# A change to a kernel

A Trainium2 kernel in raw Bass. Each change is traced through the code before it is run; then its result is given, and at the end why.

## The inputs

From the reference program:

~~~python
kernel_name = 'mk_adaln_d1_jaxref_r8_86e2e6'
~~~

The reference program's inputs, by name, type and shape:

~~~text
L0_attn_x: float32 [8, 256, 128]
L0_attn_time_decay: float32 [128]
L0_attn_time_first: float32 [128]
L0_attn_time_shift: float32 [1, 1, 128]
L0_attn_Wk: float32 [128, 128]
L0_attn_Wv: float32 [128, 128]
L0_attn_Wr: float32 [128, 128]
L0_attn_Wck: float32 [128, 512]
L0_attn_Wcv: float32 [512, 128]
L0_attn_Wcr: float32 [128, 128]
L0_attn_ln1_g: float32 [128]
L0_attn_ln1_b: float32 [128]
L0_attn_ln2_g: float32 [128]
L0_attn_ln2_b: float32 [128]
L0_ffn_w_gate: float32 [128, 8]
L0_ffn_w1: float32 [8, 128, 256]
L0_ffn_w3: float32 [8, 128, 256]
L0_ffn_w2: float32 [8, 256, 128]
L0_c: float32 [8, 128]
L0_wmod: float32 [128, 768]
~~~

## The kernel

This version passes the check below. Parts that the changes do not touch are left out, as marked.

~~~python
from contextlib import ExitStack
import concourse.bass as bass
from concourse import mybir
F32 = mybir.dt.float32
I32 = mybir.dt.int32
U32 = mybir.dt.uint32
ALU = mybir.AluOpType
ACT = mybir.ActivationFunctionType
AX_X = mybir.AxisListType.X
RMAX = bass.bass_isa.ReduceOp.max
P = 128
LN_EPS = 1e-5
MIN_GATE = 0.25
PP_START = -1e38
R_CAP = 2.0 ** 60
K_SAFE = 12.0
W_SAFE = 16.0
class Steps:
    def __init__(self, sem, names):
        self.sem, self.per = sem, len(names)
        self.at = {n: i + 1 for i, n in enumerate(names)}
        self.now = 0
    def value(self, group, name):
        return group * self.per + self.at[name]
    def step(self, name):
        assert self.at[name] == self.now % self.per + 1, name
        self.now += 1
        return 1
def first(g):
    return isinstance(g, int) and g == 0
def adaln_rwkv_moe(nc, x, time_decay, time_first, time_shift, Wk, Wv, Wr, Wck, Wcv, Wcr,
                   ln1_g, ln1_b, ln2_g, ln2_b, w_gate, w1, w3, w2, c, wmod, out):
    B, T, C = x.shape
    E, _, HID = w1.shape
    assert C == P and P % B == 0
    TS = P // B
    NT = T // TS
    GT = 2
    NG = NT // GT
    GS = GT * TS
    GN = GT * P
    N = B * T
    QT = 4
    NQ = NT // QT
# ... lines 45 to 52 stand in the diff
        def pb(name):
            return ctx.enter_context(nc.psum_tensor(name, [P, 512], F32))
        def sem(name):
            return ctx.enter_context(nc.semaphore(name))
        def steps(name, names):
            return Steps(sem(name), names)
        X = sb("X", [P, NT, C])
        H = sb("H", [P, NT, C])
        HSh = sb("HSh", [P, B + N])
        K = sb("K", [P, N])
        V = sb("V", [P, N])
        SR = sb("SR", [P, N])
        Q = sb("Q", [P, N])
        YS = sb("YS", [P, N])
        H3T = sb("H3T", [P, N])
# ... lines 68 to 81 left out
        MOD = sb("MOD", [P, 6, C])
        GSG = sb("GSG", [P, 2, C])
        GAB = sb("GAB", [P, 2, C])
        VEC = sb("VEC", [P, 8])
        w_v, u_v, g1_v, b1_v, g2_v, b2_v, sh_v = (VEC[:, i:i + 1] for i in range(7))
        UE = sb("UE", [P, 2])
# ... lines 88 to 97 left out
        KM = sb("KM", [P, 6])
        KMM = sb("KMM", [P, 1])
        KMA = sb("KMA", [P, 1])
        FLAG = sb("FLAG", [P, 1], I32)
        REC = sb("REC", [P, GS + 1, 6, B])
        RQ, RG, RR_, RBB, RU, RINV = range(6)
        F1 = sb("F1", [P, GS, B])
        F2 = sb("F2", [P, GS, B])
        F2V = sb("F2V", [P, GS, B])
        E1 = sb("E1", [P, GS, B])
        E2 = sb("E2", [P, GS, B])
        EB = sb("EB", [P, GS, B])
        EAA = sb("EAA", [P, GS, B])
        E2V = sb("E2V", [P, GS, B])
        DEN = sb("DEN", [P, GS, B])
        NUM = sb("NUM", [P, GS, B])
        RDEN = sb("RDEN", [P, GS, B])
        YY = sb("YY", [P, GN])
        AA = sb("AA", [P, GS + 1, B])
        ATT = sb("ATT", [P, GN])
        X1 = sb("X1", [P, GT, C])
# ... lines 119 to 139 left out
        WE = sb("WE", [P, GT, E])
        SL = sb("SL", [P, 2, HM * GN])
        HT = sb("HT", [P, 2, HM, GN])
# ... lines 143 to 156 left out
        pH3 = [pb("pH3a"), pb("pH3b")]
        pY = pb("pY")
        pA, pB, pC = pb("pA"), pb("pB"), pb("pC")
        x_first, x_rest = sem("x_first"), sem("x_rest")
        vec_in, c_in, wmod_in, wkvr_in = sem("vec_in"), sem("c_in"), sem("wmod_in"), sem("wkvr_in")
        mix_in, w1_in, w3_in, w2_in = sem("mix_in"), sem("w1_in"), sem("w3_in"), sem("w2_in")
        stored = sem("stored")
        pool_const = steps("pool_const", ["zero", "ident", "rest"])
        mod_act = steps("mod_act", ["silu", "ct"])
        mod_pe = steps("mod_pe", ["ct", "mod"])
        mod_dve = steps("mod_dve", ["copy0", "copy1", "ca", "cb", "sign", "abs", "size", "gate"])
        ln_dve = steps("ln_dve", [("st", n) for n in range(QT)] + [("ag", n) for n in range(QT)] + ["eps"]
                       + [("n", n) for n in range(QT)] + ["scaled", "h"]
                       + [("st2", n) for n in range(QT)] + [("ag2", n) for n in range(QT)] + ["eps2"]
                       + [("n2", n) for n in range(QT)])
        ln_pool = steps("ln_pool", ["rs", "rs2"])
# ... lines 173 to 185 stand in the diff
                                "t1", "xa", ("st3", 0), ("st3", 1), ("ag3", 0), ("ag3", 1), "eps3",
                                ("n3", 0), ("n3", 1),
                                "lg", ("mx", 0), ("mx", 1), ("ix", 0), ("ix", 1), "df", "ixf", "p1", "p2",
                                ("w", 0, 0), ("w", 0, 1), ("w", 1, 0), ("w", 1, 1), "wt"])
        a_pool = steps("a_pool", ["rs", "xg", "xr", "rs3", "hc", "h3"])
        a_act = steps("a_act", ["carry", "hs2", "rr", "re0", "sq0", "re1", "sq1", "h3s", "h3t", "th"])
        e_order = ["h0", "h1", "y0"] + [f"{n}{e + d}" for e in range(1, E - 1) for n, d in (("h", 1), ("y", 0))] \
            + [f"y{E - 1}"]
# ... lines 194 to 200 stand in the diff
        x_tok = x.rearrange("b (j s) c -> s b j c", s=TS)
        out_tok = out.rearrange("b (j s) c -> s b j c", s=TS)
        def row(v):
            return v.rearrange("(p o) -> p o", o=1)
        def cols(g, n=GN):
            return bass.ds(g * n, n)
# ... lines 207 to 212 left out
        def _(sp):
            for n in range(QT):
                sp.dma_start(X[:, n, :], x_tok[:, :, n, :]).then_inc(x_first, 16)
# ... lines 216 to 230 left out
        def _(pool):
            pool.memset(zero[:], 0.0).then_inc(pool_const.sem, pool_const.step("zero"))
            pool.wait_ge(pool_const.sem, pool_const.value(0, "zero"))
            pool.affine_select(out=ident[:], in_=zero[:], compare_op=ALU.not_equal, fill=1.0, base=0,
                                               pattern=[[-1, P]], channel_multiplier=1).then_inc(pool_const.sem, pool_const.step("ident"))
# ... lines 236 to 238 left out
            pool.memset(NHALF[:], -0.5).then_inc(pool_const.sem, pool_const.step("rest"))
            pool.wait_ge(pool_const.sem, pool_const.value(0, "rest"))
            def first_stage(q):
                for k, (eps, rs) in enumerate((("eps", "rs"), ("eps2", "rs2"))):
                    pool.wait_ge(ln_dve.sem, ln_dve.value(q, eps))
                    pool.tensor_tensor(RS[:, k, :], VE[:, k, :], NHALF[:], ALU.pow).then_inc(ln_pool.sem, ln_pool.step(rs))
            first_stage(0)
            with pool.Fori(1, NQ) as q:
                first_stage(q)
            pool.wait_ge(dk_dve.sem, dk_dve.value(0, "max"))
# ... lines 249 to 255 stand in the diff
                pool.tensor_tensor(DEN[:], EB[:], E2[:], ALU.add).then_inc(y_pool.sem, y_pool.step("den"))
            def a_ln2(g):
                pool.wait_ge(a_dve.sem, a_dve.value(g, "eps"))
                pool.tensor_tensor(RS[:, 0, 0:GT], VE[:, 0, 0:GT], NHALF[:, 0:GT], ALU.pow).then_inc(a_pool.sem, a_pool.step("rs"))
            def a_residual(g):
                pool.wait_ge(a_dve.sem, a_dve.value(g, "xa"))
                pool.tensor_tensor(XG[:], XA[:], gate_rows(0), ALU.mult).then_inc(a_pool.sem, a_pool.step("xg"))
                pool.wait_ge(a_pool.sem, a_pool.value(g, "xg"))
                pool.tensor_tensor(X[:, ranks(g), :], XG[:], X[:, ranks(g), :], ALU.add).then_inc(a_pool.sem, a_pool.step("xr"))
            def a_ln3(g):
                pool.wait_ge(a_dve.sem, a_dve.value(g, "eps3"))
# ... lines 267 to 274 left out
            def accumulate(g, e):
# ... lines 276 to 280 left out
                else:
                    pool.wait_ge(e_pool.sem, e_pool.value(g, f"a{e - 1}"))
                    pool.tensor_tensor(ACC[:], ACC[:], YW[:, e % 2], ALU.add).then_inc(e_pool.sem, e_pool.step(f"a{e}"))
            def finish(g):
                pool.wait_ge(e_pool.sem, e_pool.value(g, f"a{E - 1}"))
                pool.tensor_tensor(OG[:], ACC[:], gate_rows(1), ALU.mult).then_inc(e_pool.sem, e_pool.step("og"))
# ... lines 287 to 289 left out
                pool.tensor_tensor(OUT[:], OG[:], X[:, ranks(g), :], ALU.add).then_inc(e_pool.sem, e_pool.step("out"))
# ... lines 291 to 294 left out
            def turn(ya, e_g):
                if ya is not None:
                    y_part(ya)
                for e in range(E):
# ... lines 299 to 311 stand in the diff
                    finish(e_g)
            turn(0, None)
            turn(1, 0)
            with pool.Fori(1, NG - 1) as g:
# ... lines 316 to 318 left out
        def _(act):
# ... lines 320 to 329 left out
            act.wait_ge(mod_pe.sem, mod_pe.value(0, "ct"))
            act.copy(CT[:], pB[:, 0:P]).then_inc(mod_act.sem, mod_act.step("ct"))
            act.wait_ge(vec_in, 16 * 7)
            act.wait_ge(pool_const.sem, pool_const.value(0, "zero"))
            act.activation(HSh[:, 0:B], zero[:, 0:B], ACT.Identity, bias=sh_v).then_inc(shift_set, 1)
            def first_stage(q):
                act.wait_ge(ln_pe.sem, ln_pe.value(q, "t"))
                act.activation(HSh[:, bass.ds(q * QN + B, QN)], pA[:], ACT.Identity, bias=b1_v,
                                           scale=g1_v).then_inc(ln_act.sem, ln_act.step("hs"))
                act.wait_ge(ln_pe.sem, ln_pe.value(q, "k"))
                act.activation(H3T[:, cols(q, QN)], pH1[0][:], ACT.Abs).then_inc(ln_act.sem, ln_act.step("abs_k"))
                act.copy(K[:, cols(q, QN)], pH1[0][:]).then_inc(ln_act.sem, ln_act.step("k"))
                act.wait_ge(ln_pe.sem, ln_pe.value(q, "v"))
                act.copy(V[:, cols(q, QN)], pH3[0][:]).then_inc(ln_act.sem, ln_act.step("v"))
# ... lines 344 to 355 stand in the diff
                with act.Fori(0, T) as t:
                    act.wait_ge(slow_dve, t * 17 + 7)
                    act.activation(sE[:], sD[:], ACT.Exp).then_inc(slow_act, 1)
                    act.wait_ge(slow_dve, t * 17 + 16)
                    act.activation(sL[:], sBB[:], ACT.Ln).then_inc(slow_act, 1)
            def a_hs2(g):
                if not first(g):
                    act.wait_ge(a_pe.sem, a_pe.value(g - 1, "kk1"))
                    act.copy(HS2[:, 0:B], HS2[:, GN:GN + B]).then_inc(a_act.sem, a_act.step("carry"))
                    act.wait_ge(a_act.sem, a_act.value(g, "carry"))
                else:
                    act.activation(HS2[:, 0:B], zero[:, 0:B], ACT.Identity, bias=sh_v) \
                        .then_inc(a_act.sem, a_act.step("carry"))
                act.wait_ge(a_pe.sem, a_pe.value(g, "t_x2"))
                act.activation(HS2[:, B:B + GN], pA[:, 0:GN], ACT.Identity, bias=b2_v, scale=g2_v).then_inc(a_act.sem, a_act.step("hs2"))
            def a_mix(g):
                act.wait_ge(a_pe.sem, a_pe.value(g, "rr"))
                act.activation(RRT[:], pA[:, 0:GN], ACT.Tanh, scale=0.5).then_inc(a_act.sem, a_act.step("rr"))
# ... lines 374 to 380 left out
            def a_h3(g):
                act.wait_ge(a_pe.sem, a_pe.value(g, "t_h3"))
                act.copy(H3S[:], pB[:, 0:GN]).then_inc(a_act.sem, a_act.step("h3s"))
                act.copy(H3T[:, cols(g)], pB[:, 0:GN]).then_inc(a_act.sem, a_act.step("h3t"))
            def a_gate(g):
                act.wait_ge(a_dve.sem, a_dve.value(g, "df"))
# ... lines 387 to 395 stand in the diff
                if e >= 2:
                    act.wait_ge(e_pool.sem, e_pool.value(g, f"a{max(e - 2, 1)}"))
                elif not first(g):
                    act.wait_ge(e_pool.sem, e_pool.value(g - 1, f"a{E - 2 + e}"))
                act.wait_ge(e_pe.sem, e_pe.value(g, f"y{e}"))
                if e == 0:
                    act.wait_ge(e_dve.sem, e_dve.value(g, "we"))
                for t in range(GT):
                    act.activation(YW[:, e % 2, t], pY[:, t * C:(t + 1) * C], ACT.Copy,
                                              scale=WE[:, t, e:e + 1]).then_inc(e_act.sem, e_act.step(f"w{e}.{t}"))
            def turn(ya, e_g):
                if e_g is not None:
                    silu(e_g, 0)
                for e in range(E):
                    if e_g is not None:
                        if e + 1 < E:
# ... lines 412 to 424 stand in the diff
            with act.Fori(1, NG - 1) as g:
                turn(g + 1, g)
            turn(None, NG - 1)
        @block.vector
        def _(dve):
            def wait_apart(semaphore, value):
# ... lines 431 to 451 stand in the diff
                def one(t, n):
# ... lines 453 to 607 stand in the diff
                    dve.wait_ge(a_pool.sem, a_pool.value(g - 1, "hc"))
# ... lines 609 to 682 stand in the diff
                dve.memset(sPP[:], PP_START)
                dve.memset(sAA[:], 0.0)
                dve.memset(sBB[:], 1.0).then_inc(slow_copy, 1)
                dve.wait_ge(slow_copy, 1)
                dve.sem_clear(slow_copy)
                with dve.Fori(0, T) as t:
# ... lines 689 to 712 left out
                    link(dve.tensor_tensor(sT[:, 6], sT[:, 4], sE[:, 1], ALU.add))
                    link(dve.reciprocal(sT[:, 7], sT[:, 6]))
                    link(dve.tensor_tensor(YS[:, cols(t, B)], sT[:, 0], sT[:, 7], ALU.mult))
                    link(dve.tensor_tensor(sBB[:], sT[:, 5], sE[:, 3], ALU.add))
# ... lines 717 to 724 stand in the diff
                general_path()
            turn(1, 0, None)
            turn(2, 1, 0)
            with dve.Fori(1, NG - 2) as g:
# ... lines 729 to 732 left out
        def _(pe):
            pe.wait_ge(pool_const.sem, pool_const.value(0, "ident"))
            pe.wait_ge(mod_act.sem, mod_act.value(0, "silu"))
            pe.transpose(pB[:, 0:P], CS[:], ident[:]).then_inc(mod_pe.sem, mod_pe.step("ct"))
# ... lines 737 to 739 left out
            pe.matmul(pY[:, 0:256], CT[:], WMOD[:, 512:768], start=True, stop=True).then_inc(mod_pe.sem, mod_pe.step("mod"))
            pe.wait_ge(wkvr_in, 48)
            pe.wait_ge(shift_set, 1)
            def first_stage(q):
                if not first(q):
                    pe.wait_ge(ln_act.sem, ln_act.value(q - 1, "r"))
                for n in range(QT):
                    pe.wait_ge(ln_dve.sem, ln_dve.value(q, ("n2", n)))
                    ins = pe.transpose(pA[:, n * P:(n + 1) * P], HN[:, n, :], ident[:])
                ins.then_inc(ln_pe.sem, ln_pe.step("t"))
                pe.wait_ge(ln_act.sem, ln_act.value(q, "hs"))
                for w, p, name in ((WK, pH1[0], "k"), (WV, pH3[0], "v"), (WR, pH1[1], "r")):
                    pe.matmul(p[:], w[:], HSh[:, cols(q, QN)], start=True, stop=True).then_inc(ln_pe.sem, ln_pe.step(name))
# ... lines 753 to 758 left out
            pe.wait_ge(mod_dve.sem, mod_dve.value(0, "copy1"))
# ... lines 760 to 767 left out
                pe.wait_ge(y_dve.sem, y_dve.value(g, "att"))
                to_tokens(g, lambda n: ATT[:, n * P:(n + 1) * P], pA, "t_att")
            def a_x2(g):
                pe.wait_ge(a_dve.sem, a_dve.value(g, ("n", GT - 1)))
                to_tokens(g, lambda n: X2N[:, n, :], pA, "t_x2")
# ... lines 773 to 797 left out
            def a_logits(g):
                pe.wait_ge(a_act.sem, a_act.value(g, "h3s"))
                for n in range(GT):
                    ins = pe.matmul(pC[:, n * E:(n + 1) * E], H3S[:, n * P:(n + 1) * P], WG[:], start=True, stop=True)
                ins.then_inc(a_pe.sem, a_pe.step("logits"))
            def hidden(g, e):
# ... lines 804 to 819 stand in the diff
                    pe.wait_ge(e_act.sem, e_act.value(g - 1, f"w{E - 1}.{GT - 1}"))
                for n in range(GT):
                    for m in range(HM):
# ... lines 823 to 825 left out
            def turn(ya, e_g):
                if e_g is not None:
                    hidden(e_g, 0)
                for e in range(E):
                    if e_g is not None:
                        if e + 1 < E:
# ... lines 832 to 848 stand in the diff
            with pe.Fori(1, NG - 1) as g:
                turn(g + 1, g)
# ... lines 851 to 873 left out
~~~

## The check

Each version is built for the chip and then run in the instruction-level simulator with its race detector on. The run must end, and the outputs must be finite and agree with the reference within bounds. A version can fail by a data race, a semaphore race, a deadlock, NaN or inf, wrong values, a read of memory that it has not written, or a refusal by the build. The simulator fills memory that was never written with NaN and refuses most reads of bytes that still belong to an earlier tile.

## Change 1, to the kernel above

~~~diff
--- before.py
+++ after.py
@@ -45,8 +45,7 @@
     QN = QT * P
     FM = Wck.shape[1] // P
     HM = HID // P
-    STEPS_OF_SLOT = [0, 5, 5, 5, 5, 4, 4, 4]
-    assert sum(STEPS_OF_SLOT) == GS and len(STEPS_OF_SLOT) == E
+    RP = 4
     with ExitStack() as ctx:
         def sb(name, shape, dt=F32):
             return ctx.enter_context(nc.sbuf_tensor(name, shape, dt))
@@ -173,13 +172,13 @@
         ln_pe = steps("ln_pe", ["t", "k", "v", "r"])
         ln_act = steps("ln_act", ["hs", "abs_k", "k", "v", "r"])
         shift_set = sem("shift_set")
-        dk_dve = steps("dk_dve", ["dk", "clip", "km", "wu", "um", "max", "flag"])
-        q_act = steps("q_act", ["u", "iu", "q"])
+        dk_dve = steps("dk_dve", ["dk0", "clip0", "dk", "clip", "km", "wu", "um", "max", "flag"])
+        q_act = steps("q_act", ["u", "iu", "q0", "q"])
         kmax_all = sem("kmax_all")
         wkv = steps("wkv", ["q", "carry"] + [(n, s) for s in range(GS) for n in ("rb", "u", "inv", "g")])
-        wkv_start = steps("wkv_start", ["z", "g", "bb", "inv", "aa"])
-        y_dve = steps("y_dve", ["f1", "f2", "f2v"] + [("aa", b) for b in range(B)]
-                      + ["e1", "e2", "eb", "ea", "carry", "num", "rden", "y", "att"])
+        wkv_start = steps("wkv_start", ["z", "g", "bb", "inv"])
+        y_dve = steps("y_dve", ["f1", "f2", "e1", "e2", "eb", "f2v"] + [("aa", b) for b in range(B)]
+                      + ["ea", "carry", "num"] + [("rden", i) for i in range(RP)] + ["y", "att"])
         y_pool = steps("y_pool", ["e2v", "den"])
         a_pe = steps("a_pe", ["t_att", "t_x2", "rr", "kk0", "kk1", "kv", "t_h3", "logits"])
         a_dve = steps("a_dve", ["x1", ("st", 0), ("st", 1), ("ag", 0), ("ag", 1), "eps", ("n", 0), ("n", 1),
@@ -194,7 +193,7 @@
         e_pe = steps("e_pe", e_order)
         act_order = [n for o in e_order for n in ([f"s{o[1:]}"] if o[0] == "h" else [f"w{o[1:]}.{t}" for t in range(GT)])]
         e_act = steps("e_act", act_order)
-        e_dve = steps("e_dve", ["we"] + [f"m{e}" for e in range(E)])
+        e_dve = steps("e_dve", ["we"] + [f"m{e}.{m}" for e in range(E) for m in range(HM)])
         e_pool = steps("e_pool", [f"a{e}" for e in range(1, E)] + ["og", "out"])
         passed = sem("passed")
         slow_dve, slow_act, slow_copy = sem("slow_dve"), sem("slow_act"), sem("slow_copy")
@@ -249,7 +248,7 @@
             pool.partition_all_reduce(KMA[:], KMM[:], P, RMAX).then_inc(kmax_all, 1)
             def y_part(g):
                 if not first(g):
-                    pool.wait_ge(y_dve.sem, y_dve.value(g - 1, "rden"))
+                    pool.wait_ge(y_dve.sem, y_dve.value(g - 1, ("rden", RP - 1)))
                 pool.wait_ge(y_dve.sem, y_dve.value(g, "e2"))
                 pool.tensor_tensor(E2V[:], E2[:], tile3(V[:, cols(g)]), ALU.mult).then_inc(y_pool.sem, y_pool.step("e2v"))
                 pool.wait_ge(y_dve.sem, y_dve.value(g, "eb"))
@@ -299,13 +298,12 @@
                     if e_g is not None and e >= 2:
                         accumulate(e_g, e - 1)
                     if ya is not None:
-                        if e == 1:
+                        if e == 2:
                             a_ln2(ya)
-                        if e == 4:
+                        if e == 6:
                             a_residual(ya)
-                        if e == 5:
                             a_ln3(ya)
-                        if e == 6:
+                        if e == 7:
                             a_h3(ya)
                 if e_g is not None:
                     accumulate(e_g, E - 1)
@@ -344,12 +342,14 @@
                 act.wait_ge(ln_pe.sem, ln_pe.value(q, "r"))
                 act.activation(SR[:, cols(q, QN)], pH1[1][:], ACT.Tanh, scale=0.5).then_inc(ln_act.sem, ln_act.step("r"))
             first_stage(0)
+            act.activation(UE[:, 0:1], u_v, ACT.Exp).then_inc(q_act.sem, q_act.step("u"))
+            act.activation(UE[:, 1:2], u_v, ACT.Exp, scale=-1.0).then_inc(q_act.sem, q_act.step("iu"))
+            act.wait_ge(dk_dve.sem, dk_dve.value(0, "clip0"))
+            act.activation(Q[:, 0:GN], YS[:, 0:GN], ACT.Exp, bias=w_v).then_inc(q_act.sem, q_act.step("q0"))
             with act.Fori(1, NQ) as q:
                 first_stage(q)
-            act.activation(UE[:, 0:1], u_v, ACT.Exp).then_inc(q_act.sem, q_act.step("u"))
-            act.activation(UE[:, 1:2], u_v, ACT.Exp, scale=-1.0).then_inc(q_act.sem, q_act.step("iu"))
             act.wait_ge(dk_dve.sem, dk_dve.value(0, "clip"))
-            act.activation(Q[:, 0:N - B], YS[:, 0:N - B], ACT.Exp, bias=w_v).then_inc(q_act.sem, q_act.step("q"))
+            act.activation(Q[:, GN:N - B], YS[:, GN:N - B], ACT.Exp, bias=w_v).then_inc(q_act.sem, q_act.step("q"))
             act.wait_ge(dk_dve.sem, dk_dve.value(0, "flag"))
             outside = act.value_load(FLAG[0:1, 0:1])
             with act.If(outside > 0):
@@ -387,9 +387,9 @@
                 act.activation(TH[:], DF[:], ACT.Tanh, scale=0.5).then_inc(a_act.sem, a_act.step("th"))
             def silu(g, e):
                 if e >= 2:
-                    act.wait_ge(e_dve.sem, e_dve.value(g, f"m{e - 2}"))
+                    act.wait_ge(e_dve.sem, e_dve.value(g, f"m{e - 2}.{HM - 1}"))
                 elif not first(g):
-                    act.wait_ge(e_dve.sem, e_dve.value(g - 1, f"m{E - 2 + e}"))
+                    act.wait_ge(e_dve.sem, e_dve.value(g - 1, f"m{E - 2 + e}.{HM - 1}"))
                 act.wait_ge(e_pe.sem, e_pe.value(g, f"h{e}"))
                 act.activation(SL[:, e % 2], pH1[e % 2][:], ACT.Silu).then_inc(e_act.sem, e_act.step(f"s{e}"))
             def weigh(g, e):
@@ -412,13 +412,12 @@
                             silu(e_g, e + 1)
                         weigh(e_g, e)
                     if ya is not None:
-                        if e == 2:
+                        if e == 3:
                             a_hs2(ya)
-                        if e == 3:
+                        if e == 4:
                             a_mix(ya)
-                        if e == 6:
+                        if e == 7:
                             a_h3(ya)
-                        if e == 7:
                             a_gate(ya)
             turn(0, None)
             turn(1, 0)
@@ -431,21 +430,21 @@
                 dve.wait_ge(semaphore, value)
                 if not isinstance(value, int):
                     dve.sem_inc(passed, 1)
-            dve.wait_ge(mod_pe.sem, mod_pe.value(0, "mod"))
-            mod2 = MOD[:].rearrange("p k c -> p (k c)")
-            dve.tensor_copy(mod2[:, 0:512], pH3[1][:]).then_inc(mod_dve.sem, mod_dve.step("copy0"))
-            dve.tensor_copy(mod2[:, 512:768], pY[:, 0:256]).then_inc(mod_dve.sem, mod_dve.step("copy1"))
-            dve.wait_ge(mod_dve.sem, mod_dve.value(0, "copy1"))
-            dve.tensor_scalar(MOD[:, 1, :], MOD[:, 1, :], 1.0, None, ALU.add).then_inc(mod_dve.sem, mod_dve.step("ca"))
-            dve.tensor_scalar(MOD[:, 4, :], MOD[:, 4, :], 1.0, None, ALU.add).then_inc(mod_dve.sem, mod_dve.step("cb"))
-            gates = MOD[:].rearrange("p (i k) c -> p i k c", i=2)[:, :, 2, :]
-            dve.tensor_scalar(GSG[:], gates, 0.0, 2.0, ALU.is_ge, ALU.mult).then_inc(mod_dve.sem, mod_dve.step("sign"))
-            dve.scalar_tensor_tensor(GAB[:], gates, -1.0, gates, ALU.mult, ALU.max).then_inc(mod_dve.sem, mod_dve.step("abs"))
-            dve.wait_ge(mod_dve.sem, mod_dve.value(0, "abs"))
-            dve.tensor_scalar(GAB[:], GAB[:], MIN_GATE, None, ALU.max).then_inc(mod_dve.sem, mod_dve.step("size"))
-            dve.wait_ge(mod_dve.sem, mod_dve.value(0, "size"))
-            dve.scalar_tensor_tensor(GAB[:], GSG[:], -1.0, GAB[:], ALU.add, ALU.mult).then_inc(mod_dve.sem, mod_dve.step("gate"))
-            dve.wait_ge(pool_const.sem, pool_const.value(0, "rest"))
+            def modulation():
+                dve.wait_ge(mod_pe.sem, mod_pe.value(0, "mod"))
+                mod2 = MOD[:].rearrange("p k c -> p (k c)")
+                dve.tensor_copy(mod2[:, 0:512], pH3[1][:]).then_inc(mod_dve.sem, mod_dve.step("copy0"))
+                dve.tensor_copy(mod2[:, 512:768], pY[:, 0:256]).then_inc(mod_dve.sem, mod_dve.step("copy1"))
+                dve.wait_ge(mod_dve.sem, mod_dve.value(0, "copy1"))
+                dve.tensor_scalar(MOD[:, 1, :], MOD[:, 1, :], 1.0, None, ALU.add).then_inc(mod_dve.sem, mod_dve.step("ca"))
+                dve.tensor_scalar(MOD[:, 4, :], MOD[:, 4, :], 1.0, None, ALU.add).then_inc(mod_dve.sem, mod_dve.step("cb"))
+                gates = MOD[:].rearrange("p (i k) c -> p i k c", i=2)[:, :, 2, :]
+                dve.tensor_scalar(GSG[:], gates, 0.0, 2.0, ALU.is_ge, ALU.mult).then_inc(mod_dve.sem, mod_dve.step("sign"))
+                dve.scalar_tensor_tensor(GAB[:], gates, -1.0, gates, ALU.mult, ALU.max).then_inc(mod_dve.sem, mod_dve.step("abs"))
+                dve.wait_ge(mod_dve.sem, mod_dve.value(0, "abs"))
+                dve.tensor_scalar(GAB[:], GAB[:], MIN_GATE, None, ALU.max).then_inc(mod_dve.sem, mod_dve.step("size"))
+                dve.wait_ge(mod_dve.sem, mod_dve.value(0, "size"))
+                dve.scalar_tensor_tensor(GAB[:], GSG[:], -1.0, GAB[:], ALU.add, ALU.mult).then_inc(mod_dve.sem, mod_dve.step("gate"))
             def first_stage(q):
                 def tiles(n=None):
                     return bass.ds(q * QT, QT) if n is None else bass.ds(q * QT + n, 1)
@@ -453,155 +452,210 @@
                     return t[:, tiles(n), :].rearrange("p o c -> p (o c)")
                 for n in range(QT):
                     dve.bn_stats(STAT[:, 0, n, :], one(X, n)).then_inc(ln_dve.sem, ln_dve.step(("st", n)))
+                    yield
                 for n in range(QT):
                     wait_apart(ln_dve.sem, ln_dve.value(q, ("st", n)))
                     dve.bn_aggr(MV[:, 0, n, :], STAT[:, 0, n, :]).then_inc(ln_dve.sem, ln_dve.step(("ag", n)))
+                    yield
                 dve.wait_ge(ln_dve.sem, ln_dve.value(q, ("ag", QT - 1)))
                 dve.tensor_scalar(VE[:, 0, :], MV[:, 0, :, 1], LN_EPS, None, ALU.add).then_inc(ln_dve.sem, ln_dve.step("eps"))
+                yield
                 dve.wait_ge(ln_pool.sem, ln_pool.value(q, "rs"))
                 for n in range(QT):
                     dve.tensor_scalar(XN[:, n, :], one(X, n), MV[:, 0, n, 0:1], RS[:, 0, n:n + 1],
                                                   ALU.subtract, ALU.mult).then_inc(ln_dve.sem, ln_dve.step(("n", n)))
+                    yield
+                if first(q):
+                    modulation()
                 dve.wait_ge(ln_dve.sem, ln_dve.value(q, ("n", QT - 1)))
                 dve.tensor_tensor(XN[:], XN[:], MOD[:, 1:2, :].broadcast_to((P, QT, C)), ALU.mult).then_inc(ln_dve.sem, ln_dve.step("scaled"))
+                yield
                 dve.wait_ge(ln_dve.sem, ln_dve.value(q, "scaled"))
                 dve.tensor_tensor(H[:, tiles(), :], XN[:], MOD[:, 0:1, :].broadcast_to((P, QT, C)),
                                               ALU.add).then_inc(ln_dve.sem, ln_dve.step("h"))
+                yield
                 wait_apart(ln_dve.sem, ln_dve.value(q, "h"))
                 for n in range(QT):
                     dve.bn_stats(STAT[:, 1, n, :], one(H, n)).then_inc(ln_dve.sem, ln_dve.step(("st2", n)))
+                    yield
                 for n in range(QT):
                     wait_apart(ln_dve.sem, ln_dve.value(q, ("st2", n)))
                     dve.bn_aggr(MV[:, 1, n, :], STAT[:, 1, n, :]).then_inc(ln_dve.sem, ln_dve.step(("ag2", n)))
+                    yield
                 dve.wait_ge(ln_dve.sem, ln_dve.value(q, ("ag2", QT - 1)))
                 dve.tensor_scalar(VE[:, 1, :], MV[:, 1, :, 1], LN_EPS, None, ALU.add).then_inc(ln_dve.sem, ln_dve.step("eps2"))
+                yield
                 dve.wait_ge(ln_pool.sem, ln_pool.value(q, "rs2"))
                 if not first(q):
                     dve.wait_ge(ln_pe.sem, ln_pe.value(q - 1, "t"))
                 for n in range(QT):
                     dve.tensor_scalar(HN[:, n, :], one(H, n), MV[:, 1, n, 0:1], RS[:, 1, n:n + 1],
                                                   ALU.subtract, ALU.mult).then_inc(ln_dve.sem, ln_dve.step(("n2", n)))
-            dve.wait_ge(x_first, 16 * QT)
-            first_stage(0)
-            dve.wait_ge(x_rest, 16 * (NT - QT))
-            with dve.Fori(1, NQ) as q:
-                first_stage(q)
-            dve.wait_ge(ln_act.sem, ln_act.value(NQ - 1, "k"))
-            dve.wait_ge(vec_in, 16 * 7)
-            dve.tensor_tensor(YS[:, 0:N - B], K[:, 0:N - B], K[:, B:N], ALU.subtract).then_inc(dk_dve.sem, dk_dve.step("dk"))
-            dve.wait_ge(dk_dve.sem, dk_dve.value(0, "dk"))
-            dve.tensor_scalar(YS[:, 0:N - B], YS[:, 0:N - B], -2.0 * K_SAFE, 2.0 * K_SAFE,
-                                          ALU.max, ALU.min).then_inc(dk_dve.sem, dk_dve.step("clip"))
-            dve.tensor_reduce(KM[:, 0:1], H3T[:], AX_X, ALU.max).then_inc(dk_dve.sem, dk_dve.step("km"))
-            dve.scalar_tensor_tensor(KM[:, 4:6], VEC[:, 0:2], -1.0, VEC[:, 0:2], ALU.mult, ALU.max).then_inc(dk_dve.sem, dk_dve.step("wu"))
-            dve.wait_ge(dk_dve.sem, dk_dve.value(0, "wu"))
-            dve.tensor_scalar(KM[:, 1:3], KM[:, 4:6], K_SAFE / W_SAFE, None, ALU.mult).then_inc(dk_dve.sem, dk_dve.step("um"))
-            dve.wait_ge(dk_dve.sem, dk_dve.value(0, "um"))
-            dve.tensor_reduce(KMM[:], KM[:, 0:3], AX_X, ALU.max).then_inc(dk_dve.sem, dk_dve.step("max"))
-            dve.wait_ge(kmax_all, 1)
-            dve.tensor_scalar(FLAG[:], KMA[:], -1.0, None, ALU.is_gt).then_inc(dk_dve.sem, dk_dve.step("flag"))
+                    yield
+            def first_difference():
+                dve.wait_ge(ln_act.sem, ln_act.value(0, "k"))
+                dve.wait_ge(vec_in, 16 * 7)
+                dve.tensor_tensor(YS[:, 0:GN], K[:, 0:GN], K[:, B:GN + B], ALU.subtract) \
+                    .then_inc(dk_dve.sem, dk_dve.step("dk0"))
+                dve.wait_ge(dk_dve.sem, dk_dve.value(0, "dk0"))
+                dve.tensor_scalar(YS[:, 0:GN], YS[:, 0:GN], -2.0 * K_SAFE, 2.0 * K_SAFE, ALU.max, ALU.min) \
+                    .then_inc(dk_dve.sem, dk_dve.step("clip0"))
+            def other_differences():
+                dve.wait_ge(ln_act.sem, ln_act.value(NQ - 1, "k"))
+                dve.tensor_tensor(YS[:, GN:N - B], K[:, GN:N - B], K[:, GN + B:N], ALU.subtract) \
+                    .then_inc(dk_dve.sem, dk_dve.step("dk"))
+                dve.wait_ge(dk_dve.sem, dk_dve.value(0, "dk"))
+                dve.tensor_scalar(YS[:, GN:N - B], YS[:, GN:N - B], -2.0 * K_SAFE, 2.0 * K_SAFE,
+                                  ALU.max, ALU.min).then_inc(dk_dve.sem, dk_dve.step("clip"))
+                yield
+                dve.tensor_reduce(KM[:, 0:1], H3T[:], AX_X, ALU.max).then_inc(dk_dve.sem, dk_dve.step("km"))
+                dve.scalar_tensor_tensor(KM[:, 4:6], VEC[:, 0:2], -1.0, VEC[:, 0:2], ALU.mult, ALU.max) \
+                    .then_inc(dk_dve.sem, dk_dve.step("wu"))
+                yield
+                dve.wait_ge(dk_dve.sem, dk_dve.value(0, "wu"))
+                dve.tensor_scalar(KM[:, 1:3], KM[:, 4:6], K_SAFE / W_SAFE, None, ALU.mult) \
+                    .then_inc(dk_dve.sem, dk_dve.step("um"))
+                yield
+                dve.wait_ge(dk_dve.sem, dk_dve.value(0, "um"))
+                dve.tensor_reduce(KMM[:], KM[:, 0:3], AX_X, ALU.max).then_inc(dk_dve.sem, dk_dve.step("max"))
+                for _ in range(6):
+                    yield
+                dve.wait_ge(kmax_all, 1)
+                dve.tensor_scalar(FLAG[:], KMA[:], K_SAFE, None, ALU.is_gt).then_inc(dk_dve.sem, dk_dve.step("flag"))
+            def rest_of_first_stage():
+                dve.wait_ge(x_rest, 16 * (NT - QT))
+                for q in range(1, NQ):
+                    yield from first_stage(q)
+                yield from other_differences()
             dve.memset(REC[:, 0, :, :], 0.0).then_inc(wkv_start.sem, wkv_start.step("z"))
             dve.wait_ge(wkv_start.sem, wkv_start.value(0, "z"))
             dve.memset(REC[:, 0, RG, :], 1.0).then_inc(wkv_start.sem, wkv_start.step("g"))
             dve.memset(REC[:, 0, RBB, :], 1.0).then_inc(wkv_start.sem, wkv_start.step("bb"))
             dve.memset(REC[:, 0, RINV, :], 1e30).then_inc(wkv_start.sem, wkv_start.step("inv"))
-            dve.memset(AA[:, 0, :], 0.0).then_inc(wkv_start.sem, wkv_start.step("aa"))
-            dve.wait_ge(wkv_start.sem, wkv_start.value(0, "aa"))
-            dve.wait_ge(q_act.sem, q_act.value(0, "q"))
+            dve.wait_ge(wkv_start.sem, wkv_start.value(0, "inv"))
             def wkv_begin(g):
                 if not first(g):
-                    dve.wait_ge(wkv.sem, wkv.value(g - 1, ("g", GS - 1)))
+                    dve.wait_ge(y_dve.sem, y_dve.value(g - 1, "eb"))
                 dve.tensor_copy(REC[:, 0:GS, RQ, :], tile3(Q[:, cols(g)])).then_inc(wkv.sem, wkv.step("q"))
                 if first(g):
-                    dve.tensor_copy(KM[:, 3:4], KM[:, 0:1]).then_inc(wkv.sem, wkv.step("carry"))
+                    dve.memset(AA[:, 0, :], 0.0).then_inc(wkv.sem, wkv.step("carry"))
                 else:
                     dve.tensor_copy(REC[:, 0, RG:, :], REC[:, GS, RG:, :]).then_inc(wkv.sem, wkv.step("carry"))
                 dve.wait_ge(wkv.sem, wkv.value(g, "carry"))
-            def wkv_steps(g, s0, s1):
-                for s in range(s0, s1):
+            def wkv_steps(g, side):
+                for s in range(GS):
                     if s > 0:
                         dve.wait_ge(wkv.sem, wkv.value(g, ("g", s - 1)))
                     u2 = REC[:, s, RU:RU + 1, :].broadcast_to((P, 2, B))
                     dve.scalar_tensor_tensor(REC[:, s + 1, RR_:RBB + 1, :], u2, 1.0,
                                                       REC[:, s, RQ:RG + 1, :], ALU.add, ALU.mult).then_inc(wkv.sem, wkv.step(("rb", s)))
+                    next(side, None)
                     dve.wait_ge(wkv.sem, wkv.value(g, ("rb", s)))
                     dve.scalar_tensor_tensor(REC[:, s + 1, RU, :], REC[:, s + 1, RR_, :], R_CAP,
                                                       REC[:, s + 1, RBB, :], ALU.min, ALU.mult).then_inc(wkv.sem, wkv.step(("u", s)))
                     dve.reciprocal(REC[:, s + 1, RINV, :], REC[:, s + 1, RR_, :]).then_inc(wkv.sem, wkv.step(("inv", s)))
+                    next(side, None)
                     dve.wait_ge(wkv.sem, wkv.value(g, ("inv", s)))
                     dve.tensor_scalar(REC[:, s + 1, RG, :], REC[:, s + 1, RINV, :], 1.0 / R_CAP, 1.0,
                                                ALU.max, ALU.min).then_inc(wkv.sem, wkv.step(("g", s)))
-            def y_scan(g):
-                dve.wait_ge(wkv.sem, wkv.value(g, ("g", GS - 1)))
-                dve.tensor_scalar(F1[:], REC[:, 0:GS, RR_, :], 1.0, None, ALU.min).then_inc(y_dve.sem, y_dve.step("f1"))
-                dve.tensor_scalar(F2[:], REC[:, 0:GS, RINV, :], 1.0, None, ALU.min).then_inc(y_dve.sem, y_dve.step("f2"))
-                dve.wait_ge(y_dve.sem, y_dve.value(g, "f2"))
+                    next(side, None)
+                for _ in side:
+                    pass
+            def y_records(g):
                 if first(g):
                     dve.wait_ge(ln_act.sem, ln_act.value(NQ - 1, "r"))
-                    dve.wait_ge(q_act.sem, q_act.value(0, "iu"))
+                else:
+                    dve.wait_ge(y_dve.sem, y_dve.value(g - 1, "att"))
+                    dve.wait_ge(y_pool.sem, y_pool.value(g - 1, "den"))
+                dve.wait_ge(wkv.sem, wkv.value(g, ("g", GS - 1)))
+                dve.tensor_scalar(F1[:], REC[:, 0:GS, RR_, :], 1.0, None, ALU.min) \
+                    .then_inc(y_dve.sem, y_dve.step("f1"))
+                dve.tensor_scalar(F2[:], REC[:, 0:GS, RINV, :], 1.0, None, ALU.min) \
+                    .then_inc(y_dve.sem, y_dve.step("f2"))
+                dve.tensor_scalar(E1[:], REC[:, 0:GS, RR_, :], UE[:, 1:2], 1.0, ALU.mult, ALU.min) \
+                    .then_inc(y_dve.sem, y_dve.step("e1"))
+                dve.tensor_scalar(E2[:], REC[:, 0:GS, RINV, :], UE[:, 0:1], 1.0, ALU.mult, ALU.min) \
+                    .then_inc(y_dve.sem, y_dve.step("e2"))
+                dve.wait_ge(y_dve.sem, y_dve.value(g, "e1"))
+                dve.tensor_tensor(EB[:], E1[:], REC[:, 0:GS, RBB, :], ALU.mult).then_inc(y_dve.sem, y_dve.step("eb"))
+            def y_scan(g):
+                dve.wait_ge(y_dve.sem, y_dve.value(g, "f2"))
                 dve.tensor_tensor(F2V[:], F2[:], tile3(V[:, cols(g)]), ALU.mult).then_inc(y_dve.sem, y_dve.step("f2v"))
+                yield
                 dve.wait_ge(y_dve.sem, y_dve.value(g, "f2v"))
                 for b in range(B):
                     dve.tensor_tensor_scan(AA[:, 1:, b], F1[:, :, b], F2V[:, :, b], AA[:, 0, b:b + 1],
-                                                      ALU.mult, ALU.add).then_inc(y_dve.sem, y_dve.step(("aa", b)))
-                if not first(g):
-                    dve.wait_ge(y_pool.sem, y_pool.value(g - 1, "den"))
-                dve.tensor_scalar(E1[:], REC[:, 0:GS, RR_, :], UE[:, 1:2], 1.0, ALU.mult, ALU.min).then_inc(y_dve.sem, y_dve.step("e1"))
-                dve.tensor_scalar(E2[:], REC[:, 0:GS, RINV, :], UE[:, 0:1], 1.0, ALU.mult, ALU.min).then_inc(y_dve.sem, y_dve.step("e2"))
-                dve.wait_ge(y_dve.sem, y_dve.value(g, "e1"))
-                dve.tensor_tensor(EB[:], E1[:], REC[:, 0:GS, RBB, :], ALU.mult).then_inc(y_dve.sem, y_dve.step("eb"))
+                                           ALU.mult, ALU.add).then_inc(y_dve.sem, y_dve.step(("aa", b)))
+                    if b % 2:
+                        yield
+                dve.wait_ge(y_dve.sem, y_dve.value(g, ("aa", B - 1)))
                 dve.tensor_tensor(EAA[:], E1[:], AA[:, 0:GS, :], ALU.mult).then_inc(y_dve.sem, y_dve.step("ea"))
+                yield
+            def y_att(g):
                 dve.wait_ge(y_dve.sem, y_dve.value(g, "ea"))
                 dve.tensor_copy(AA[:, 0, :], AA[:, GS, :]).then_inc(y_dve.sem, y_dve.step("carry"))
-            def y_att(g):
                 dve.wait_ge(y_pool.sem, y_pool.value(g, "e2v"))
-                dve.wait_ge(y_dve.sem, y_dve.value(g, "carry"))
                 dve.tensor_tensor(NUM[:], EAA[:], E2V[:], ALU.add).then_inc(y_dve.sem, y_dve.step("num"))
+                yield
                 dve.wait_ge(y_pool.sem, y_pool.value(g, "den"))
-                dve.reciprocal(RDEN[:], DEN[:]).then_inc(y_dve.sem, y_dve.step("rden"))
-                dve.wait_ge(y_dve.sem, y_dve.value(g, "rden"))
+                piece = GS // RP
+                for i in range(RP):
+                    dve.reciprocal(RDEN[:, i * piece:(i + 1) * piece, :], DEN[:, i * piece:(i + 1) * piece, :]) \
+                        .then_inc(y_dve.sem, y_dve.step(("rden", i)))
+                    yield
+                dve.wait_ge(y_dve.sem, y_dve.value(g, ("rden", RP - 1)))
                 dve.tensor_tensor(tile3(YY[:]), NUM[:], RDEN[:], ALU.mult).then_inc(y_dve.sem, y_dve.step("y"))
+                yield
                 wait_apart(y_dve.sem, y_dve.value(g, "y"))
                 with dve.If(outside > 0):
                     dve.tensor_copy(YY[:], YS[:, cols(g)]).then_inc(slow_copy, 1)
                     wait_apart(slow_copy, g + 1)
                 if not first(g):
                     dve.wait_ge(a_pe.sem, a_pe.value(g - 1, "t_att"))
-                dve.scalar_tensor_tensor(ATT[:], SR[:, cols(g)], 1.0, YY[:], ALU.add, ALU.mult).then_inc(y_dve.sem, y_dve.step("att"))
+                dve.scalar_tensor_tensor(ATT[:], SR[:, cols(g)], 1.0, YY[:], ALU.add, ALU.mult) \
+                    .then_inc(y_dve.sem, y_dve.step("att"))
+                yield
             def norm(g, src, k, stat, aggr, eps):
                 for n in range(GT):
                     dve.bn_stats(STAT[:, k, n, :], src(n)).then_inc(a_dve.sem, a_dve.step((stat, n)))
+                    yield
                 for n in range(GT):
                     wait_apart(a_dve.sem, a_dve.value(g, (stat, n)))
                     dve.bn_aggr(MV[:, k, n, :], STAT[:, k, n, :]).then_inc(a_dve.sem, a_dve.step((aggr, n)))
+                    yield
                 dve.wait_ge(a_dve.sem, a_dve.value(g, (aggr, GT - 1)))
                 dve.tensor_scalar(VE[:, k, 0:GT], MV[:, k, 0:GT, 1], LN_EPS, None, ALU.add).then_inc(a_dve.sem, a_dve.step(eps))
+                yield
             def xr(g):
                 return lambda n: X[:, bass.ds(g * GT + n, 1), :].rearrange("p o c -> p (o c)")
             def a_x1(g):
                 dve.wait_ge(a_pe.sem, a_pe.value(g, "t_att"))
                 pa = pA[:, 0:GN].rearrange("p (n c) -> p n c", c=C)
                 dve.scalar_tensor_tensor(X1[:], pa, 0.5, H[:, ranks(g), :], ALU.mult, ALU.add).then_inc(a_dve.sem, a_dve.step("x1"))
+                yield
                 wait_apart(a_dve.sem, a_dve.value(g, "x1"))
-                norm(g, lambda n: X1[:, n, :], 0, "st", "ag", "eps")
+                yield from norm(g, lambda n: X1[:, n, :], 0, "st", "ag", "eps")
             def a_x2(g):
                 dve.wait_ge(a_pool.sem, a_pool.value(g, "rs"))
                 for n in range(GT):
                     dve.tensor_scalar(X2N[:, n, :], X1[:, n, :], MV[:, 0, n, 0:1], RS[:, 0, n:n + 1],
                                                  ALU.subtract, ALU.mult).then_inc(a_dve.sem, a_dve.step(("n", n)))
+                    yield
             def a_mixed(g):
                 dve.wait_ge(a_pe.sem, a_pe.value(g, "kv"))
                 dve.wait_ge(a_act.sem, a_act.value(g, "rr"))
                 kv = pA[:, 0:GN].rearrange("p (n c) -> p n c", c=C)
                 dve.scalar_tensor_tensor(T1[:], RRT[:].rearrange("p (n c) -> p n c", c=C), 1.0, kv,
                                                     ALU.add, ALU.mult).then_inc(a_dve.sem, a_dve.step("t1"))
+                yield
                 dve.wait_ge(a_dve.sem, a_dve.value(g, "t1"))
                 if not first(g):
                     dve.wait_ge(a_pool.sem, a_pool.value(g - 1, "xg"))
                 dve.scalar_tensor_tensor(XA[:], T1[:], 0.5, X1[:], ALU.mult, ALU.add).then_inc(a_dve.sem, a_dve.step("xa"))
+                yield
             def a_stats3(g):
                 wait_apart(a_pool.sem, a_pool.value(g, "xr"))
-                norm(g, xr(g), 1, "st3", "ag3", "eps3")
+                yield from norm(g, xr(g), 1, "st3", "ag3", "eps3")
             def a_n3(g):
                 dve.wait_ge(a_pool.sem, a_pool.value(g, "rs3"))
                 if not first(g):
@@ -609,74 +663,95 @@
                 for n in range(GT):
                     dve.tensor_scalar(N3[:, n, :], xr(g)(n), MV[:, 1, n, 0:1], RS[:, 1, n:n + 1],
                                                  ALU.subtract, ALU.mult).then_inc(a_dve.sem, a_dve.step(("n3", n)))
+                    yield
             def a_top2(g):
                 dve.wait_ge(a_pe.sem, a_pe.value(g, "logits"))
                 dve.tensor_copy(LG[:], pC[:, 0:GT * E].rearrange("p (n e) -> p n e", e=E)).then_inc(a_dve.sem, a_dve.step("lg"))
+                yield
                 wait_apart(a_dve.sem, a_dve.value(g, "lg"))
                 for n in range(GT):
                     dve.max(MX[:, n, :], LG[:, n, :]).then_inc(a_dve.sem, a_dve.step(("mx", n)))
+                    yield
                 wait_apart(a_dve.sem, a_dve.value(g, ("mx", GT - 1)))
                 for n in range(GT):
                     dve.max_index(IX[:, n, :], MX[:, n, :], LG[:, n, :]).then_inc(a_dve.sem, a_dve.step(("ix", n)))
+                    yield
                 dve.tensor_tensor(DF[:], MX[:, :, 0], MX[:, :, 1], ALU.subtract).then_inc(a_dve.sem, a_dve.step("df"))
+                yield
                 dve.wait_ge(a_dve.sem, a_dve.value(g, ("ix", GT - 1)))
                 dve.tensor_copy(IXF[:], IX[:, :, 0:2]).then_inc(a_dve.sem, a_dve.step("ixf"))
+                yield
             def a_weights(g):
                 dve.wait_ge(a_act.sem, a_act.value(g, "th"))
                 dve.tensor_scalar(PR[:, :, 0], TH[:], 0.5, 0.5, ALU.mult, ALU.add).then_inc(a_dve.sem, a_dve.step("p1"))
+                yield
                 dve.tensor_scalar(PR[:, :, 1], TH[:], -0.5, 0.5, ALU.mult, ALU.add).then_inc(a_dve.sem, a_dve.step("p2"))
+                yield
                 dve.wait_ge(a_dve.sem, a_dve.value(g, "p2"))
                 for n in range(GT):
                     for k in range(2):
                         dve.tensor_scalar(WA[:, k, n, :], IOTA[:], IXF[:, n, k:k + 1], PR[:, n, k:k + 1],
                                                      ALU.is_equal, ALU.mult).then_inc(a_dve.sem, a_dve.step(("w", n, k)))
+                        yield
                 dve.wait_ge(a_dve.sem, a_dve.value(g, ("w", 1, 1)))
                 dve.tensor_tensor(WT[:], WA[:, 0], WA[:, 1], ALU.add).then_inc(a_dve.sem, a_dve.step("wt"))
+                yield
             def weights_in(g):
                 if not first(g):
                     dve.wait_ge(e_act.sem, e_act.value(g - 1, f"w{E - 1}.{GT - 1}"))
                 dve.wait_ge(a_dve.sem, a_dve.value(g, "wt"))
                 dve.tensor_copy(WE[:], WT[:]).then_inc(e_dve.sem, e_dve.step("we"))
+                yield
             def hidden(g, e):
                 if e >= 2:
                     dve.wait_ge(e_pe.sem, e_pe.value(g, f"y{e - 2}"))
                 elif not first(g):
                     dve.wait_ge(e_pe.sem, e_pe.value(g - 1, f"y{E - 2 + e}"))
                 dve.wait_ge(e_act.sem, e_act.value(g, f"s{e}"))
-                dve.tensor_tensor(HT[:, e % 2].rearrange("p m n -> p (m n)"), SL[:, e % 2],
-                                             pH3[e % 2][:], ALU.mult).then_inc(e_dve.sem, e_dve.step(f"m{e}"))
+                for m in range(HM):
+                    part = slice(m * GN, (m + 1) * GN)
+                    dve.tensor_tensor(HT[:, e % 2, m, :], SL[:, e % 2, part], pH3[e % 2][:, part], ALU.mult) \
+                        .then_inc(e_dve.sem, e_dve.step(f"m{e}.{m}"))
+                    yield
+            def side_work(ya, e_g):
+                def expert(e):
+                    if e_g is not None:
+                        yield from hidden(e_g, e)
+                if e_g is not None:
+                    yield from weights_in(e_g)
+                yield from expert(0)
+                if ya is not None:
+                    yield from y_scan(ya)
+                yield from expert(1)
+                if ya is not None:
+                    yield from y_att(ya)
+                yield from expert(2)
+                if ya is not None:
+                    yield from a_x1(ya)
+                yield from expert(3)
+                if ya is not None:
+                    yield from a_x2(ya)
+                yield from expert(4)
+                yield from expert(5)
+                if ya is not None:
+                    yield from a_mixed(ya)
+                yield from expert(6)
+                if ya is not None:
+                    yield from a_stats3(ya)
+                    yield from a_n3(ya)
+                yield from expert(7)
+                if ya is not None:
+                    yield from a_top2(ya)
+                    yield from a_weights(ya)
             def turn(w_g, ya, e_g):
-                if e_g is not None:
-                    weights_in(e_g)
-                    hidden(e_g, 0)
                 if ya is not None:
-                    y_scan(ya)
-                if e_g is not None:
-                    hidden(e_g, 1)
-                if ya is not None:
-                    y_att(ya)
+                    y_records(ya)
+                side = side_work(ya, e_g)
                 if w_g is not None:
                     wkv_begin(w_g)
-                done = 0
-                for e in range(E):
-                    if e_g is not None and e >= 2:
-                        hidden(e_g, e)
-                    if w_g is not None:
-                        wkv_steps(w_g, done, done + STEPS_OF_SLOT[e])
-                        done += STEPS_OF_SLOT[e]
-                    if ya is not None:
-                        if e == 0:
-                            a_x1(ya)
-                        if e == 1:
-                            a_x2(ya)
-                        if e == 4:
-                            a_mixed(ya)
-                        if e == 5:
-                            a_stats3(ya)
-                            a_n3(ya)
-                        if e == 7:
-                            a_top2(ya)
-                            a_weights(ya)
+                    wkv_steps(w_g, side)
+                for _ in side:
+                    pass
             def general_path():
                 count = [0]
                 per = 17
@@ -717,8 +792,15 @@
                     dve.wait_ge(slow_act, t * 2 + 2)
                     link(dve.tensor_tensor(sPP[:], sT[:, 8], sL[:], ALU.add))
                     assert count[0] == per
+            dve.wait_ge(pool_const.sem, pool_const.value(0, "rest"))
+            dve.wait_ge(x_first, 16 * QT)
+            for _ in first_stage(0):
+                pass
+            first_difference()
+            dve.wait_ge(q_act.sem, q_act.value(0, "q0"))
             wkv_begin(0)
-            wkv_steps(0, 0, GS)
+            wkv_steps(0, rest_of_first_stage())
+            dve.wait_ge(q_act.sem, q_act.value(0, "q"))
             dve.wait_ge(dk_dve.sem, dk_dve.value(0, "flag"))
             outside = dve.value_load(FLAG[0:1, 0:1])
             with dve.If(outside > 0):
@@ -804,16 +886,16 @@
                 if e == 0:
                     pe.wait_ge(a_act.sem, a_act.value(g, "h3t"))
                 if e >= 2:
-                    pe.wait_ge(e_dve.sem, e_dve.value(g, f"m{e - 2}"))
+                    pe.wait_ge(e_dve.sem, e_dve.value(g, f"m{e - 2}.{HM - 1}"))
                 elif not first(g):
-                    pe.wait_ge(e_dve.sem, e_dve.value(g - 1, f"m{E - 2 + e}"))
+                    pe.wait_ge(e_dve.sem, e_dve.value(g - 1, f"m{E - 2 + e}.{HM - 1}"))
                 for w, p in ((W1, pH1[e % 2]), (W3, pH3[e % 2])):
                     for m in range(HM):
                         ins = pe.matmul(p[:, m * GN:(m + 1) * GN], w[:, e, m * P:(m + 1) * P], H3T[:, cols(g)],
                                         start=True, stop=True)
                 ins.then_inc(e_pe.sem, e_pe.step(f"h{e}"))
             def project(g, e):
-                pe.wait_ge(e_dve.sem, e_dve.value(g, f"m{e}"))
+                pe.wait_ge(e_dve.sem, e_dve.value(g, f"m{e}.{HM - 1}"))
                 if e >= 1:
                     pe.wait_ge(e_act.sem, e_act.value(g, f"w{e - 1}.{GT - 1}"))
                 elif not first(g):
@@ -832,17 +914,16 @@
                             hidden(e_g, e + 1)
                         project(e_g, e)
                     if ya is not None:
-                        if e == 1:
+                        if e == 2:
                             a_att(ya)
-                        if e == 2:
+                        if e == 3:
                             a_x2(ya)
-                        if e == 3:
+                        if e == 4:
                             a_mix(ya)
-                        if e == 4:
+                        if e == 5:
                             a_kv(ya)
-                        if e == 6:
+                        if e == 7:
                             a_h3(ya)
-                        if e == 7:
                             a_logits(ya)
             turn(0, None)
             turn(1, 0)
~~~

### Trace

1. Hunks in order.
 - `STEPS_OF_SLOT` goes and `RP = 4` comes. Its old assert gives GS = 32 and E = 8, so with GT = 2, TS = 16, B = 8, GN = 256, QN = 512.
 - Step lists: `dk_dve` and `q_act` gain first-group entries, `wkv_start` loses "aa", `y_dve` is reordered with four "rden" steps, `e_dve` has one step per (e, m).
 - Pool: `y_part` waits the last "rden"; slots of `a_ln2`, `a_residual`, `a_ln3`, `a_h3` move.
 - ACT: UE and Q[:, 0:GN] are made before the loop, the rest of Q after it; silu waits and slots change.
 - DVE: modulation moves into `first_stage(0)`; stages become generators; differences split; the FLAG threshold goes from -1.0 to K_SAFE; `y_records` is new; side work runs between recurrence steps.
 - PE: m waits and slots change.

2. Do step names match emission order? `Steps.step` asserts it.
 - y_dve emits f1, f2, e1, e2, eb in `y_records`; f2v, aa0..7, ea in `y_scan`; carry, num, rden0..3, y, att in `y_att`. The list is the same.
 - dk_dve emits dk0, clip0, dk, clip, km, wu, um, max, flag: same.
 - q_act emits u, iu, q0, q: same. wkv_start emits z, g, bb, inv: same.
 - e_dve emits we, m0.0, m0.1, ..., m7.1, with HM = 2 from the 512-column bank. The a_dve order x1, st, ag, eps, n, t1, xa, st3... holds in the side order.

3. Modulation: does "scaled" read a stale MOD[:, 1]? "ca" is step 5 of mod_dve, and the wait for "size" (7) lies between it and XN's multiply, so it has landed. MOD[:, 0] comes from copy0, covered too. PE's mod matmul output sits in pH3[1] and pY; first-stage matmuls use pA, pH1[0], pH3[0], pH1[1], which are other banks. PE issues its mod matmul before its first_stage, so the later DVE wait has no cycle.

4. Start-up cycle? DVE's `first_difference` waits ln_act k(0), which ACT issues in first_stage(0). ACT then waits clip0 = 2, which DVE issues after dk0. K[:, B:GN+B] ends at column 264, inside the 512 written. ACT writes Q[:, 0:256], step q0 = 3, and DVE waits 3. `wkv_begin(0)` reads exactly Q[:, 0:256]. DVE then emits stage q = 1 as side work; PE q = 1 waits r(0), ACT q = 1 follows q0. The last stage feeds k(NQ-1), then dk and clip (4), ACT's q (4), and max to pool and `kmax_all`. Pool reaches that reduce after its own loop, whose eps waits DVE has met. No cycle.

5. Hazards in the unrolled stage: VE is rewritten for q+1 only after DVE waited rs(q). HN waits ln_pe t(q-1). XN is rewritten after DVE waited h. STAT, MV and H reads each have their wait. `wait_apart` with an integer is a plain wait.

6. Recurrence with gaps. For s = 0, rb writes REC[:,1,RR:RBB] after the carry wait; u and inv wait rb; g waits inv; s = 1 waits g(0). At s = 31 index 32 is written, within GS+1. The side instructions never touch REC. The old KM[:, 3:4] copy is gone and nothing printed reads it.

7. Does `wkv_begin(g+1)` overwrite REC still needed? It waits eb(g). REC readers of group g are the recurrence's own steps, its carry copy, f1, f2, e1, e2, eb, all issued before or at eb; the Vector queue is FIFO. No REC read remains in `y_scan`. The carry copies REC[:, 32, RG:] to REC[:, 0, RG:]: disjoint.

8. `y_records(g)` rewrites F1, F2, E1, E2, EB. Readers on pool are E2V and DEN of g-1; it waits y_pool den(g-1). DVE readers are closed by att(g-1). The removed wait for "iu": DVE has waited q_act q = 4 before turn(1, 0, None), above iu = 2. Pool reads V after e2, which follows the wait on ln_act r(NQ-1). Its DEN and E2V rewrites wait the last rden(g-1), issued after NUM.

9. AA: row 0 is zeroed in `wkv_begin(0)` and the carry waited. Group g's scan reads row 0 after att(g-1), past "carry". The carry copy waits ea, itself after all aa.

10. Side-order deadlock, middle turn. DVE: m0, scan, m1, att, m2, x1, m3, x2, m4, m5, mixed, m6, stats3, n3, m7, top2.
 - PE e=2: h3, y2 (needs m2), then t_att (att precedes m2). DVE x1 waits t_att and owes PE nothing.
 - Pool e=2: a1, then ln2 waits eps, from x1 before m3. m3 needs s3 at ACT e=2, before hs2. PE e=3: y3 needs m3, then t_x2 needs n, issued after m3.
 - ACT e=3: hs2 after w3; m4 needs s4, issued before hs2. PE e=5: y5 needs m5, issued before mixed waits kv.
 - Pool e=6: a5, xg, xr after xa; rs3 after eps3, and DVE issues m6 before stats3. w7 needs a5, already done. Pool e=7: a6 then h3, whose n3 precedes m7.
 - PE e=7: y7 needs m7, then t_h3, logits after h3s; ACT does w7, h3s, then df. Everything advances.

11. Banks: DVE reads pH3[e%2] in two halves. PE rewrites it for e+2 after m{e}.1, and `project` waits m{e}.1 too; silu rewrites SL after the last m. pA for t_att(g) follows att(g), issued after mixed(g-1) read pA. The Trainium skill's PSUM page asks for guarding by bank and quadrant; these waits do so. PE's mixing lines are left out.

12. FLAG. Previously `KMA > -1.0` was always true, so YS came from the general path; now small |k|, w and u use the fast result. Is it the same arithmetic? f1 = min(r,1), f2 = min(1/r,1), bb' = (1+r·bb)·min(1/r,1), and r' = (1+u)·exp(k−k'+w), meaning pp' = k + ln(1+u) + w. The general path also adds Ln of BB to a maximum, as far as shown. At s = 0, r = 0, u = 0, g = 1, inv = 1e30: E1 = 0, E2 = 1, DEN = 1, finite. RDEN's four pieces of 8 cover 32. The clip ±24 cannot bite when |k| ≤ 12. The cap leaves large r with e2 near 0. Last B columns of Q were also read before; their writer is not printed.

13. Generators inside `dve.Fori` and `dve.If`: there is no yield inside the If, so no recurrence instruction falls in the conditional. Leftover side work is drained after step 31.

14. Weighing: no fault closed against the kernel. The riskiest access is the REC overwrite in `wkv_begin`, closed by the wait for `y_dve.value(g - 1, "eb")`. Remaining doubt is the fast path's values, now exposed, and left-out lines. The forecast is a pass.

Verdict before the run: it passes the check (chance of passing: 80 in 100).

### Result

The version passed the check.

## Why change 1 passed

A near version read memory that it had not written, or went out of bounds:

~~~text
RuntimeError: Attempt to read data for sbuf tensor KM (id: 44) accessed memory that's uninitialized
~~~

From that version to this one:

~~~diff
--- before.py
+++ after.py
@@ -177,5 +177,5 @@
         kmax_all = sem("kmax_all")
         wkv = steps("wkv", ["q", "carry"] + [(n, s) for s in range(GS) for n in ("rb", "u", "inv", "g")])
-        wkv_start = steps("wkv_start", ["z", "g", "bb", "inv", "aa"])
+        wkv_start = steps("wkv_start", ["z", "g", "bb", "inv"])
         y_dve = steps("y_dve", ["f1", "f2", "e1", "e2", "eb", "f2v"] + [("aa", b) for b in range(B)]
                       + ["ea", "carry", "num"] + [("rden", i) for i in range(RP)] + ["y", "att"])
@@ -533,6 +533,5 @@
             dve.memset(REC[:, 0, RBB, :], 1.0).then_inc(wkv_start.sem, wkv_start.step("bb"))
             dve.memset(REC[:, 0, RINV, :], 1e30).then_inc(wkv_start.sem, wkv_start.step("inv"))
-            dve.memset(AA[:, 0, :], 0.0).then_inc(wkv_start.sem, wkv_start.step("aa"))
-            dve.wait_ge(wkv_start.sem, wkv_start.value(0, "aa"))
+            dve.wait_ge(wkv_start.sem, wkv_start.value(0, "inv"))
             def wkv_begin(g):
                 if not first(g):
@@ -540,5 +539,5 @@
                 dve.tensor_copy(REC[:, 0:GS, RQ, :], tile3(Q[:, cols(g)])).then_inc(wkv.sem, wkv.step("q"))
                 if first(g):
-                    dve.tensor_copy(KM[:, 3:4], KM[:, 0:1]).then_inc(wkv.sem, wkv.step("carry"))
+                    dve.memset(AA[:, 0, :], 0.0).then_inc(wkv.sem, wkv.step("carry"))
                 else:
                     dve.tensor_copy(REC[:, 0, RG:, :], REC[:, GS, RG:, :]).then_inc(wkv.sem, wkv.step("carry"))
~~~

The easiest place to break was the first `wkv_begin(0)`. It used to follow every stage and the `"km"` reduce. Now, of the stages and differences, it follows only `first_stage(0)` and `first_difference()`, with the wait for `"q0"`, while `KM[:, 0:1]` is first written in `other_differences()`, pulled later by `next(side, None)`.

The near version kept `dve.tensor_copy(KM[:, 3:4], KM[:, 0:1])` as the group 0 "carry". Its message names `KM` as uninitialized, and that copy is the read that comes before the `"km"` write. In the kernel before the change the same copy was protected because `"km"` was issued earlier on the same engine and `"um"`, a later step of `dk_dve`, had been waited for.

This version makes the step `dve.memset(AA[:, 0, :], 0.0)`. It reads nothing, keeps the "carry" count, and is waited for by `wkv.value(g, "carry")` before the first scan reads `AA[:, 0, b:b + 1]`. `KM[:, 0:3]` is reduced only after the wait for `"um"`, value 7, which covers `"km"`, value 5.

The other early read also holds: `Q[:, 0:GN]` is written under `"q0"`, value 3, and waited for. The deciding rule, that a read by a `tensor_copy` such as this one must follow a write of the same bytes, comes from the check and the message. Chip behaviour: not run.

The trace in hindsight. The forecast was right. Step 4 decided it for `Q` and `K`. Step 6 noted "The old KM[:, 3:4] copy is gone", and step 9 put the `AA` row under the carry wait. The trace did not say that the copy would now have preceded its source's first write.

Step 3 is false in '"ca" is step 5 of mod_dve': `mod_dve` lists copy0, copy1, ca, so it is 3. The wait for `"size"`, 7, covers it all the same.

The result shows finite, agreeing values for the test's inputs, but does not show which path those inputs took, so step 14's doubt about the fast path's values is settled only if `FLAG` was 0. Step 12's account of the general path and of the last `B` columns of `Q`, and step 11's mixing banks, rested on left-out lines.

To carry over. When a recurrence is started before the setup work that used to precede it, list every operand of its opening instructions, placeholder copies included, and find the first write of each in the new issue order.
